# A change to a kernel

A Trainium2 kernel in raw Bass. Each change is traced through the code before it is run; then its result is given, and at the end why.

## The inputs

From the reference program:

~~~python
kernel_name = 'mk_conv_seq_d2_conv_nchw128_54ff0b'
~~~

The reference program's inputs, by name, type and shape:

~~~text
x: float32 [8, 128, 64, 64]
L0_conv_qkv_w: float32 [384, 128]
L0_conv_proj_w: float32 [128, 128]
L0_conv_attn_gn_g: float32 [128]
L0_conv_attn_gn_b: float32 [128]
L0_conv_he_dw_w: float32 [384, 1, 3, 3]
L0_conv_he_gn1_g: float32 [384]
L0_conv_he_gn1_b: float32 [384]
L0_conv_he_pw_w: float32 [384, 384]
L0_conv_he_gn2_g: float32 [384]
L0_conv_he_gn2_b: float32 [384]
L0_conv_alpha: float32 [1]
L0_conv_ffn_w1: float32 [256, 128]
L0_conv_ffn_gn1_g: float32 [256]
L0_conv_ffn_gn1_b: float32 [256]
L0_conv_ffn_w2: float32 [128, 256]
L0_conv_ffn_gn2_g: float32 [128]
L0_conv_ffn_gn2_b: float32 [128]
L1_conv_Wq: float32 [16, 128]
L1_conv_bq: float32 [16]
L1_conv_Wk: float32 [16, 128]
L1_conv_bk: float32 [16]
L1_conv_Wv: float32 [128, 128]
L1_conv_bv: float32 [128]
L1_conv_Wo: float32 [128, 128]
L1_conv_bo: float32 [128]
L1_conv_gamma: float32 [1]
~~~

## The kernel

This version passes the check below. Parts that the changes do not touch are left out, as marked.

~~~python
import concourse.bass as bass
from concourse import mybir
from contextlib import ExitStack
import numpy as np
B, C, H, W = 8, 128, 64, 64
N1 = H * W
HH = H // 2
N0 = HH * HH
NH, HD = 8, 16
KEEP = N0 // 2
NT = N0 // 128
PAIRS = NH // 2
R = 16
MT1 = N1 // 128
NCH = N1 // 512
TERMS = [(0, 0), (0, 1), (1, 0), (1, 1), (0, 2), (2, 0)]
KS = 16 * len(TERMS)
KA = KS + 3
COUNTS = 6
NA = 5
BISECT = 32
AIM = KEEP - 4
SLOPE = 6266.0
HALF = 0.02
V_AG, V_AB, V_H1G, V_H1B, V_H2G, V_H2B, V_F1G, V_F1B, V_F2G, V_F2B = 0, 1, 2, 5, 8, 11, 14, 16, 18, 19
V_BQK, V_BV, V_BO, V_ALPHA, V_GAMMA, NVEC = 20, 21, 22, 23, 24, 25
GN_CH = [4, 12, 12, 8, 4]
GN_BLK = [1, 3, 3, 2, 1]
GN_G = [V_AG, V_H1G, V_H2G, V_F1G, V_F2G]
GN_B = [V_AB, V_H1B, V_H2B, V_F1B, V_F2B]
GN_IND = [0, 1, 1, 4, 0]
class Chain:
    def __init__(self, eng, sem):
        self.eng, self.sem, self.n = eng, sem, 0
        eng.sem_clear(sem)
    def did(self, ins):
        self.n += 1
        ins.then_inc(self.sem, 1)
        return ins
    def wait(self):
        self.eng.wait_ge(self.sem, self.n)
    def link(self, ins):
        self.did(ins)
        self.wait()
def dwt_attention_kernel(nc, x, qkvT, projT, dw, pwT, w1T, w2T, qk1T, wv, woT, vec, cst, cstT, out,
                         images=B, taps=None):
    fp32, bf16, u32 = mybir.dt.float32, mybir.dt.bfloat16, mybir.dt.uint32
    ALU, ACT, AX = mybir.AluOpType, mybir.ActivationFunctionType, mybir.AxisListType
    ctx = ExitStack()
    with ctx:
        def sb(name, shape, dt=fp32):
            return ctx.enter_context(nc.sbuf_tensor(name, shape, dt))
        def sem(name):
            return ctx.enter_context(nc.semaphore(name))
        scr0 = nc.dram_tensor("scr0", [3, 2, 128, N0], bf16, kind="Internal").ap()
        scr1 = nc.dram_tensor("scr1", [3, 128, N0], bf16, kind="Internal").ap()
# ... lines 57 to 65 left out
        w_vo = sb("w_vo", [128, 128])
        vecs = sb("vecs", [128, NVEC])
        gbo = sb("gbo", [128, 1])
        cons = sb("cons", [128, 128 + 8 + 7 + 6 * 32])
        ident = cons[:, 0:128]
        headind = cons[:, 128:136]
        window = cons[:, 136:143]
        inds = cons[:, 143:].rearrange("p (k g) -> p k g", g=32)
        indT = sb("indT", [32, 6, 128])
        identb = sb("identb", [128, 128], bf16)
        mhalf = sb("mhalf", [128, 128])
        diag = sb("diag", [128, 27, 128])
        Xin = sb("Xin", [128, N1])
        X1 = sb("X1", [128, N1])
        arena = sb("arena", [128, 2 * NT, N0])
        QPKP = sb("QPKP", [128, 2, NH, N0], bf16)
        QP, KP = QPKP[:, 0], QPKP[:, 1]
        LL = sb("LL", [128, N0])
        PAD = sb("PAD", [128, 3, HH + 2, HH + 2])
        VT = sb("VT", [128, NT, NH, HD + 1])
        O = sb("O", [128, NT, NH, HD])
        JA = sb("JA", [128, 2, N0])
        JD = sb("JD", [128, 2, N0])
        SUM = sb("SUM", [128, 2, NT])
        CA = sb("CA", [128, 2, NT])
        CD = sb("CD", [128, 2, NT])
        TE = sb("TE", [128, 2, 2, NT])
        BR = sb("BR", [128, 2, 2, 2, NT])
        MK = sb("MK", [128, 2, 2, NT], u32)
        MK2 = sb("MK2", [128, 2, NT], u32)
        E2 = sb("E2", [128, 2, NT])
        DD = sb("DD", [128, 2, 2, NT])
        DR = sb("DR", [128, 2, NT])
        TN = sb("TN", [128, 2, NT])
        M8 = sb("M8", [128, 2, NT, 8])
        OH = sb("OH", [128, 2, NT, 7])
        PM = sb("PM", [128, 2, NT, 7])
        TS = sb("TS", [128, 2, NT])
        TR = sb("TR", [128, 2, NT])
        TP = sb("TP", [128, 2, 3, NT], bf16)
        TPT = sb("TPT", [24, 2, 128], bf16)
        FOUND = sb("FOUND", [128, 2, 1])
        FOUNDI = sb("FOUNDI", [1, 1], mybir.dt.int32)
        RO = sb("RO", [128, NT])
        SSM = sb("SSM", [128, 128])
        RN = sb("RN", [128, 128])
        BN = sb("BN", [128, 16, 6])
        MV = sb("MV", [128, 3, 2])
        ST = sb("ST", [128, 3, 2])
        GG = sb("GG", [32, 2])
        GV = sb("GV", [32, 2])
        SC = sb("SC", [128, 3])
        SH = sb("SH", [128, 3])
        SM = sb("SM", [128, 3])
        MX = sb("MX", [128, 4, NCH])
        MM = sb("MM", [128, 4])
        MR = sb("MR", [128, 4])
        MP = sb("MP", [128, 3, 4], bf16)
        MPT = sb("MPT", [12, 128], bf16)
        RD = sb("RD", [128, 4])
        JAb = JA[:, :, :].rearrange("p a n -> p (a n)").bitcast(bf16).rearrange("p (a n) -> p a n", n=N0)
        JDb = JD[:, :, :].rearrange("p a n -> p (a n)").bitcast(bf16).rearrange("p (a n) -> p a n", n=N0)
        flat = arena[:, :, :].rearrange("p a n -> p (a n)")
        DW = flat[:, 0:4 * N0].rearrange("p (k n) -> p k n", k=4)
        UU = flat[:, 4 * N0:8 * N0].rearrange("p (k n) -> p k n", k=4)
        SQ = flat[:, 8 * N0:10 * N0]
        QK = flat[:, 10 * N0:12 * N0]
        PT = flat[:, 12 * N0:15 * N0].bitcast(bf16).rearrange("p (a n) -> p a n", a=3)
        RE = flat[:, 0:2 * N0].rearrange("p (k c) -> p k c", c=128)
        OC = flat[:, 0:N0]
        Y = flat[:, N0:4 * N0].rearrange("p (k n) -> p k n", k=3)
        DL = flat[:, 4 * N0:8 * N0].rearrange("p (k n) -> p k n", k=4)
        IW = flat[:, 8 * N0:12 * N0].rearrange("p (k n) -> p k n", k=4)
        IX = flat[:, 12 * N0:16 * N0].rearrange("p (k n) -> p k n", k=4)
        HF = flat[:, 0:8 * N0].rearrange("p (o n) -> p o n", o=2)
        F2 = flat[:, 8 * N0:12 * N0]
        Q1 = flat[:, 12 * N0:13 * N0]
        PT1 = flat[:, 13 * N0:15 * N0].bitcast(bf16)[:, 0:3 * N0].rearrange("p (a n) -> p a n", a=3)
        V1 = flat[:, 0:MT1 * 129].rearrange("p (m c) -> p m c", c=129)
        P1 = flat[:, 5 * N0:7 * N0].rearrange("p (k n) -> p k n", n=512)
        ON = flat[:, 7 * N0:7 * N0 + 512].rearrange("p (i c) -> p i c", c=128)
        YO = flat[:, 8 * N0:9 * N0].rearrange("p (k n) -> p k n", n=512)
        QP1 = QPKP[:, 0].rearrange("p h n -> p (h n)")[:, 0:N1]
        KP1 = QPKP[:, 1].rearrange("p h n -> p (h n)")[:, 0:N1]
        PS = ctx.enter_context(nc.psum_tensor("PS", [128, 8, 512], fp32))
        def bank2(k):
            return PS[:, 2 * k:2 * k + 2, :].rearrange("p a n -> p (a n)")
        NWT = 13
        names = """w ws wvo cst xin dwt ll pad qk sq qkc ss ssm re rb qkn p0 r1 p1 p2 scrw qp v vt
          S eva evd t ca cd tp tt tpt qt st e p pv o apair dpair ot oc pj fnd fsum g1 g2 g3 g4 g5 dll cv y pw dl iw x1 xfree
          f1 hc ge f2 f2c f2n x2 q1 q1c p10 r11 p11 p12 scrw1 qp1 v1p v1c m mr mp mt mpt mq st1 e1 pv1 pvd on nt y1 out
          enda endd dset dimg dpr dch dgn pimg poolset""".split()
        s = {n: sem("s_" + n) for n in names}
        block = ctx.enter_context(nc.Block())
        @block.sync
        def _(sp):
            for dst, src in ((w_qkv, qkvT), (w_proj, projT), (w_dw, dw), (w_pw, pwT), (w_1, w1T), (w_2, w2T),
                             (w_qk1, qk1T), (w_v, wv), (w_oT, woT), (vecs, vec), (cons, cst), (indT, cstT)):
                sp.dma_start(dst[:], src).then_inc(s["w"], 16)
            with sp.Fori(0, images) as b:
                sp.wait_ge(s["xfree"], b + 1)
                sp.dma_start(Xin[:, :], x[bass.ds(b, 1)].rearrange("a c n -> c (a n)")).then_inc(s["xin"], 16)
                sp.wait_ge(s["p2"], b + 1)
                for a in range(3):
                    sp.dma_start(scr0[a].rearrange("q p n -> p q n"),
                                 PT[:, a, :].rearrange("p (q n) -> p q n", q=2)).then_inc(s["scrw"], 16)
                sp.wait_ge(s["scrw"], (b + 1) * 48)
                for j, (tq, tk) in enumerate(TERMS):
                    for w, (t, dst) in enumerate(((tq, QP), (tk, KP))):
                        sp.dma_start(dst[16 * j:16 * j + 16], scr0[t, w].rearrange("(h d) n -> d h n", d=HD))\
                            .then_inc(s["qp"], 16)
                with sp.Fori(0, PAIRS) as pr:
                    for hh in range(2):
                        sp.wait_ge(s["tpt"], (b * PAIRS + pr) * 2 + hh + 1)
                        for a in range(3):
                            sp.dma_start(QP[KS + a:KS + a + 1, bass.ds(pr * 2 + hh, 1), :].rearrange("p h (i n) -> p (h i) n", n=128),
                                         TPT[8 * a:8 * a + 8, hh, :]).then_inc(s["qt"], 16)
                sp.wait_ge(s["p12"], b + 1)
                for a in range(3):
                    sp.dma_start(scr1[a], PT1[:, a, :]).then_inc(s["scrw1"], 16)
                sp.wait_ge(s["scrw1"], (b + 1) * 48)
                for j, (tq, tk) in enumerate(TERMS):
                    for w, (t, dst) in enumerate(((tq, QP1), (tk, KP1))):
                        sp.dma_start(dst[16 * j:16 * j + 16].rearrange("p (j n) -> p j n", j=4),
                                     scr1[t].rearrange("(j s) n -> s j n", s=32)[16 * w:16 * w + 16]).then_inc(s["qp1"], 16)
                def max_rows(j, k):
                    sp.wait_ge(s["mpt"], k)
                    for a in range(3):
                        sp.dma_start(QP1[KS + a:KS + a + 1, bass.ds(j * 512, 512)].rearrange("p (i n) -> p i n", n=128),
                                     MPT[4 * a:4 * a + 4, :]).then_inc(s["mq"], 16)
                def store(j, k):
                    sp.wait_ge(s["y1"], k)
                    sp.dma_start(out[bass.ds(b, 1), :, bass.ds(j * 512, 512)].rearrange("a c n -> c (a n)"),
                                 YO[:, 0, :]).then_inc(s["out"], 16)
                max_rows(0, b * NCH + 1)
                with sp.Fori(0, NCH - 1) as j:
                    max_rows(j + 1, b * NCH + j + 2)
                    store(j, b * NCH + j + 1)
                store(NCH - 1, b * NCH + NCH)
            sp.wait_ge(s["out"], (images * NCH + 1) * 16)
        @block.tensor
        def _(pe):
            mm = nc.tensor.matmul
            def gn(b, g, n):
                pe.wait_ge(s["g1"], b * 5 + g + 1)
                for k in range(n):
                    last = mm(PS[0:32, 7, 0:2], inds[:, GN_IND[g] + k, :], ST[:, k, :], start=(k == 0), stop=(k == n - 1))
                last.then_inc(s["g2"], 1)
                pe.wait_ge(s["g4"], b * 5 + g + 1)
                for k in range(n):
                    last = mm(PS[:, 7, 8 + 2 * k:10 + 2 * k], indT[:, GN_IND[g] + k, :], GG[:, :], start=True, stop=True)
                last.then_inc(s["g5"], 1)
# ... lines 218 to 221 left out
            with pe.Fori(0, images) as b:
# ... lines 223 to 248 left out
                with pe.Fori(0, PAIRS) as pr:
                    P = b * PAIRS + pr
# ... lines 251 to 314 left out
                for k in range(16):
                    o, ch = divmod(k, 8)
                    if k >= 6:
                        pe.wait_ge(s["hc"], b * 16 + k - 5)
                    mm(PS[:, k % 6, :], w_1[:, 128 * o:128 * o + 128], X1[:, 512 * ch:512 * ch + 512],
                       start=True, stop=True).then_inc(s["f1"], 1)
                gn(b, 3, 2)
                for ch in range(8):
                    pe.wait_ge(s["ge"], b * 8 + 2 * (ch // 2) + 2)
                    if ch >= 6:
                        pe.wait_ge(s["f2c"], b * 8 + ch - 5)
                    for o in range(2):
                        last = mm(PS[:, ch % 6, :], w_2[:, o, :], HF[:, o, 512 * ch:512 * ch + 512], start=(o == 0), stop=(o == 1))
                    last.then_inc(s["f2"], 1)
                gn(b, 4, 1)
                pe.wait_ge(s["x2"], (b + 1) * 4)
                for j in range(4):
                    for h in range(2):
                        last = mm(PS[32 * j:32 * j + 32, h, :], w_qk1[:, :], X1[:, j * N0 + 512 * h:j * N0 + 512 * h + 512],
                                  start=True, stop=True, tile_position=(0, 32 * j))
                last.then_inc(s["q1"], 1)
                for k in range(8):
                    if k >= 4:
                        pe.wait_ge(s["v1c"], b * 8 + k - 3)
                    for m in range(4):
                        mt = 4 * k + m
                        last = mm(PS[:, 2 + k % 4, 128 * m:128 * m + 128], X1[:, 128 * mt:128 * mt + 128], w_vo[:, :],
                                  start=True, stop=True)
                    last.then_inc(s["v1p"], 1)
                pe.wait_ge(s["qp1"], (b + 1) * 192)
                pe.wait_ge(s["q1c"], b + 1)
                pe.wait_ge(s["v1c"], (b + 1) * 8)
                def maxima(j, k, base):
                    i, ch = divmod(k, NCH)
                    if k >= 3 or not isinstance(j, int):
                        pe.wait_ge(s["mr"], base + max(k - 2, 0))
                    mm(PS[:, k % 3, :], QP1[0:KS, bass.ds(j * 512 + 128 * i, 128)], KP1[0:KS, 512 * ch:512 * ch + 512],
                       start=True, stop=True).then_inc(s["m"], 1)
                def maxrow(k):
                    pe.wait_ge(s["mp"], k)
                    mm(PS[0:12, 3, 0:128], MP[:, :, :].rearrange("p a i -> p (a i)"), identb[:, :],
                       start=True, stop=True).then_inc(s["mt"], 1)
                def turn(k):
                    pe.wait_ge(s["on"], k)
                    for i in range(4):
                        last = mm(PS[:, 3, 128 * i:128 * i + 128], ON[:, i, :], ident, start=True, stop=True)
                    last.then_inc(s["nt"], 1)
                def chunk(j, more):
                    J = b * NCH + j
                    pe.wait_ge(s["mq"], (J + 1) * 48)
                    done = 0
                    for mt in range(MT1 + 1):
                        if mt < MT1:
                            if mt >= 2:
                                pe.wait_ge(s["e1"], J * MT1 + mt - 1)
                            mm(PS[:, 4 + mt % 2, :], KP1[0:KA, 128 * mt:128 * mt + 128], QP1[0:KA, bass.ds(j * 512, 512)],
                               start=True, stop=True).then_inc(s["st1"], 1)
                            if more:
                                while done < min(32, (mt + 1) * 4 // 3):
                                    maxima(j + 1, done, (J + 1) * 32)
                                    done += 1
                            if more and mt == 28:
                                maxrow(J + 2)
                        if mt >= 1:
                            m = mt - 1
                            pe.wait_ge(s["e1"], J * MT1 + m + 1)
                            if m == 0:
                                pe.wait_ge(s["on"], J + 1)
                            for i in range(4):
                                last = mm(PS[:, 6 + i // 2, 136 * (i % 2):136 * (i % 2) + 129], P1[:, m % 4, 128 * i:128 * i + 128],
                                          V1[:, m, :], start=(m == 0 and i % 2 == 0), stop=(m == MT1 - 1),
                                          skip_group_check=True)
                            last.then_inc(s["pv1"], 1)
                    if more:
                        pe.wait_ge(s["mpt"], J + 2)
                    turn(J + 2)
                for k in range(32):
                    maxima(0, k, b * NCH * 32)
                maxrow(b * NCH + 1)
                with pe.Fori(0, NCH - 1) as j:
                    chunk(j, True)
                chunk(NCH - 1, False)
        @block.scalar
        def _(act):
            A = nc.scalar.activation
            act.wait_ge(s["wvo"], 1)
            A(w_vo[:, :], PS[:, 0, 0:128], ACT.Copy).then_inc(s["ws"], 1)
            act.wait_ge(s["dset"], DSET)
            act.sem_inc(s["enda"], 1)
            act.sem_inc(s["apair"], 1)
            with act.Fori(0, images) as b:
                for k in range(4):
                    act.wait_ge(s["dwt"], b * 4 + k + 1)
                    if k == 0:
                        A(LL[:, :], UU[:, 0, :], ACT.Copy, scale=0.5).then_inc(s["ll"], 1)
                    else:
                        A(PAD[:, k - 1, 1:HH + 1, 1:HH + 1], UU[:, k, :].rearrange("p (y x) -> p y x", x=HH), ACT.Copy,
                          scale=0.5).then_inc(s["pad"], 1)
                act.wait_ge(s["qk"], b + 1)
                qk_ps = PS[:, 0:4, :].rearrange("p a n -> p (a n)")
                A(SQ, qk_ps, ACT.Square).then_inc(s["sq"], 1)
                A(QK, qk_ps, ACT.Copy).then_inc(s["qkc"], 1)
                act.wait_ge(s["v"], b + 1)
                for h in range(2):
                    last = A(VT[:, 4 * h:4 * h + 4, :, 0:HD], PS[:, h, :].rearrange("p (m h d) -> p m h d", h=NH, d=HD), ACT.Copy)
                last.then_inc(s["vt"], 1)
                act.wait_ge(s["qkn"], b + 1)
                A(PT[:, 0, :], QK, ACT.Copy).then_inc(s["p0"], 1)
                act.wait_ge(s["r1"], b + 1)
                A(PT[:, 1, :], QK, ACT.Copy).then_inc(s["p1"], 1)
                with act.Fori(0, PAIRS) as pr:
                    P = b * PAIRS + pr
# ... lines 427 to 440 left out
                    for hh in range(2):
                        act.wait_ge(s["tt"], P * 2 + hh + 1)
                        A(TPT[:, hh, :], PS[0:24, 7, 0:128], ACT.Copy).then_inc(s["tpt"], 1)
                        for mt in range(NT):
                            n = hh * NT + mt
                            act.wait_ge(s["st"], P * 2 * NT + n + 1)
                            if n >= 2:
                                act.wait_ge(s["p"], P * 2 * NT + n - 1)
                            A(JA[:, mt % 2, :], bank2(mt % 2), ACT.Exp, scale=0.25).then_inc(s["e"], 1)
                    act.wait_ge(s["e"], P * 2 * NT + 2 * NT)
                    act.sem_inc(s["apair"], 1)
                act.wait_ge(s["ot"], b + 1)
                A(OC, bank2(0), ACT.Copy).then_inc(s["oc"], 1)
                act.wait_ge(s["cst"], b * 5 + 2)
                for k in range(3):
                    A(Y[:, k, :], bank2(k), ACT.Silu, scale=SC[:, k:k + 1], bias=SH[:, k:k + 1]).then_inc(s["y"], 1)
                act.wait_ge(s["cst"], b * 5 + 3)
                for k in range(3):
                    A(DL[:, 1 + k, :], bank2(k), ACT.Identity, scale=SC[:, k:k + 1], bias=SH[:, k:k + 1]).then_inc(s["dl"], 1)
                for k in range(16):
                    o, ch = divmod(k, 8)
                    act.wait_ge(s["f1"], b * 16 + k + 1)
                    A(HF[:, o, 512 * ch:512 * ch + 512], PS[:, k % 6, :], ACT.Copy).then_inc(s["hc"], 1)
                act.wait_ge(s["cst"], b * 5 + 4)
                for q in range(4):
                    for o in range(2):
                        v = HF[:, o, N0 * q:N0 * q + N0]
                        A(v, v, ACT.Gelu, scale=SC[:, o:o + 1], bias=SH[:, o:o + 1]).then_inc(s["ge"], 1)
                for ch in range(8):
                    act.wait_ge(s["f2"], b * 8 + ch + 1)
                    A(F2[:, 512 * ch:512 * ch + 512], PS[:, ch % 6, :], ACT.Copy).then_inc(s["f2c"], 1)
                act.wait_ge(s["cst"], b * 5 + 5)
                for q in range(4):
                    v = F2[:, N0 * q:N0 * q + N0]
                    A(v, v, ACT.Identity, scale=SC[:, 0:1], bias=SH[:, 0:1]).then_inc(s["f2n"], 1)
                act.wait_ge(s["q1"], b + 1)
                A(Q1, bank2(0), ACT.Identity, bias=vecs[:, V_BQK:V_BQK + 1]).then_inc(s["q1c"], 1)
                act.wait_ge(s["q1c"], b + 1)
                A(PT1[:, 0, :], Q1, ACT.Copy).then_inc(s["p10"], 1)
                for k in range(8):
                    act.wait_ge(s["v1p"], b * 8 + k + 1)
                    A(V1[:, 4 * k:4 * k + 4, 0:128], PS[:, 2 + k % 4, :].rearrange("p (m c) -> p m c", c=128), ACT.Copy)\
                        .then_inc(s["v1c"], 1)
                    if k == 3:
                        act.wait_ge(s["r11"], b + 1)
                        A(PT1[:, 1, :], Q1, ACT.Copy).then_inc(s["p11"], 1)
                def maxrow(k):
                    act.wait_ge(s["mt"], k)
                    A(MPT[:, :], PS[0:12, 3, 0:128], ACT.Copy).then_inc(s["mpt"], 1)
                def chunk(j, more):
                    J = b * NCH + j
                    for mt in range(MT1):
                        act.wait_ge(s["st1"], J * MT1 + mt + 1)
                        act.wait_ge(s["pv1"], J * MT1 + mt + 1)
                        A(P1[:, mt % 4, :], PS[:, 4 + mt % 2, :], ACT.Exp, scale=0.25).then_inc(s["e1"], 1)
                        if more and mt == 28:
                            maxrow(J + 2)
                maxrow(b * NCH + 1)
                with act.Fori(0, NCH - 1) as j:
                    chunk(j, True)
                chunk(NCH - 1, False)
                act.wait_ge(s["e1"], (b + 1) * NCH * MT1)
                act.sem_inc(s["enda"], 1)
        @block.vector
        def _(dve):
            V = nc.vector
            def stats_to_channels(ch, g, b, n):
# ... lines 508 to 514 left out
                ch.link(V.tensor_tensor(GV[:, 0:1], GG[:, 1:2], GV[:, 0:1], ALU.subtract))
                V.tensor_scalar(GV[:, 0:1], GV[:, 0:1], 0.0, 1e-6, ALU.max, ALU.add).then_inc(s["g3"], 1)
                dve.wait_ge(s["g5"], b * 5 + g + 1)
                bc = PS[:, 7, 8:8 + 2 * n].rearrange("p (k t) -> p k t", t=2)
                ch.link(V.tensor_tensor(SC[:, 0:n], bc[:, :, 1], vecs[:, GN_G[g]:GN_G[g] + n], ALU.mult))
                ch.link(V.tensor_tensor(SM[:, 0:n], bc[:, :, 0], SC[:, 0:n], ALU.mult))
                V.tensor_tensor(SH[:, 0:n], vecs[:, GN_B[g]:GN_B[g] + n], SM[:, 0:n],
                                ALU.subtract).then_inc(s["cst"], 1)
                dve.wait_ge(s["cst"], b * 5 + g + 1)
            ch = Chain(dve, s["dset"])
            ch.did(V.memset(VT[:, :, :, HD:HD + 1], 1.0))
            ch.did(V.memset(QPKP[KS:KA, 1], 1.0))
            ch.did(V.memset(PAD[:, :, :, :], 0.0))
            ch.did(V.memset(mhalf[:, :], -0.5))
            dve.sem_inc(s["xfree"], 1)
            dve.sem_inc(s["endd"], 1)
            dve.sem_inc(s["dpair"], 1)
            dve.sem_inc(s["on"], 1)
            dve.sem_inc(s["pv1"], 4)
            dve.sem_inc(s["out"], 16)
            dve.wait_ge(s["w"], 16 * 12)
            ch.did(V.tensor_copy(identb[:, :], ident))
            for t in range(27):
                ch.did(V.tensor_scalar(diag[:, t, :], ident, w_dw[:, t:t + 1], None, ALU.mult))
            for c, n in ((V_AG, 2), (V_F2G, 2), (V_H2G, 6)):
                ch.did(V.tensor_scalar(vecs[:, c:c + n], vecs[:, c:c + n], 0.1, None, ALU.mult))
            ch.wait()
            ch.did(V.tensor_scalar(vecs[:, V_H2G:V_H2G + 6], vecs[:, V_H2G:V_H2G + 6], vecs[:, V_ALPHA:V_ALPHA + 1], None, ALU.mult))
            dve.wait_ge(s["ws"], 1)
            ch.link(V.tensor_tensor(gbo[:, :], PS[:, 1, 0:1], vecs[:, V_BO:V_BO + 1], ALU.add))
            ch.link(V.tensor_tensor(gbo[:, :], gbo[:, :], vecs[:, V_GAMMA:V_GAMMA + 1], ALU.mult))
            assert ch.n == DSET, ch.n
            with dve.Fori(0, images) as b:
                ch = Chain(dve, s["dimg"])
                dve.wait_ge(s["ss"], b + 1)
                V.tensor_scalar(SSM[:, :], PS[:, 4, 0:128], 1e-24, None, ALU.max).then_inc(s["ssm"], 1)
                dve.wait_ge(s["rb"], b + 1)
                dve.wait_ge(s["qkc"], b + 1)
                V.tensor_tensor(QK, QK, PS[:, 4:8, :].rearrange("p a n -> p (a n)"), ALU.mult).then_inc(s["qkn"], 1)
                dve.wait_ge(s["p0"], b + 1)
                V.tensor_tensor(QK, QK, PT[:, 0, :], ALU.subtract).then_inc(s["r1"], 1)
                dve.wait_ge(s["p1"], b + 1)
                V.tensor_tensor(PT[:, 2, :], QK, PT[:, 1, :], ALU.subtract).then_inc(s["p2"], 1)
                with dve.Fori(0, PAIRS) as pr:
                    P = b * PAIRS + pr
# ... lines 560 to 572 left out
                    def count(hh, k):
                        for i in range(NA, NT):
                            m = (2 * k + hh) * (NT - NA) + i - NA
                            if m >= 4:
                                dve.wait_ge(s["cd"], P * 2 * COUNTS * (NT - NA) + m - 3)
                            V.tensor_scalar(JDb[:, m % 4, :], arena[:, hh * NT + i, :], TE[:, hh, 0, i:i + 1], None,
                                            ALU.is_ge, ALU.add, accum_out=CD[:, hh, i:i + 1]).then_inc(s["cd"], 1)
                    def excess(hh, k):
                        dve.wait_ge(s["ca"], (P * 2 * COUNTS + 2 * k + hh + 1) * NA)
                        dve.wait_ge(s["cd"], (P * 2 * COUNTS + 2 * k + hh + 1) * (NT - NA))
                        cp.did(V.tensor_scalar(TE[:, hh, 1, 0:NA], CA[:, hh, 0:NA], -0.5, float(KEEP - AIM), ALU.mult, ALU.add))
                        cp.link(V.tensor_scalar(TE[:, hh, 1, NA:NT], CD[:, hh, NA:NT], float(-AIM), None, ALU.add))
# ... lines 585 to 610 left out
                    def top8(hh, i):
                        z = JD[:, i % 2, :]
                        cp.link(V.scalar_tensor_tensor(z, arena[:, hh * NT + i, :], TE[:, hh, 0, i:i + 1],
                                                       arena[:, hh * NT + i, :], ALU.is_ge, ALU.subtract, reverse1=True))
                        cp.did(V.max(M8[:, hh, i, :], z))
# ... lines 616 to 662 left out
                    def mask(hh, mt):
                        n = hh * NT + mt
                        dve.wait_ge(s["e"], P * 2 * NT + n + 1)
                        V.scalar_tensor_tensor(arena[:, n, :], bank2(mt % 2), 0.0, JA[:, mt % 2, :], ALU.is_ge, ALU.mult)\
                            .then_inc(s["p"], 1)
                    def heads_out(hh):
                        dve.wait_ge(s["pv"], P * 2 + hh + 1)
                        sums = PS[:, 6, 0:17 * NT].rearrange("p (i d) -> p i d", d=17)
                        cp.link(V.reciprocal(RO[:, :], sums[:, :, 16]))
                        V.tensor_tensor(O[:, :, bass.ds(pr * 2 + hh, 1), :].rearrange("p i h d -> p i (h d)"), sums[:, :, 0:16],
                                        RO[:, :].unsqueeze(2).to_broadcast([128, NT, 16]), ALU.mult).then_inc(s["o"], 1)
# ... lines 674 to 695 left out
                stats_to_channels(ch, 0, b, 1)
                V.tensor_scalar(DL[:, 0, :], bank2(1), SC[:, 0:1], SH[:, 0:1], ALU.mult, ALU.add).then_inc(s["dll"], 1)
                dve.wait_ge(s["dll"], b + 1)
                for g, src in ((1, "cv"), (2, "pw")):
# ... lines 700 to 716 left out
                for k in range(16):
                    o, c8 = divmod(k, 8)
                    dve.wait_ge(s["hc"], b * 16 + k + 1)
                    ch.did(V.bn_stats(BN[:, k, :], HF[:, o, 512 * c8:512 * c8 + 512]))
                ch.wait()
# ... lines 722 to 724 left out
                for k in range(8):
                    dve.wait_ge(s["f2c"], b * 8 + k + 1)
                    ch.did(V.bn_stats(BN[:, k, :], F2[:, 512 * k:512 * k + 512]))
                ch.wait()
                ch.did(V.bn_aggr(MV[:, 0, :], BN[:, 0:8, :].rearrange("p a s -> p (a s)")))
                stats_to_channels(ch, 4, b, 1)
                for q in range(4):
                    dve.wait_ge(s["f2n"], b * 4 + q + 1)
                    v = X1[:, N0 * q:N0 * q + N0]
                    V.tensor_tensor(v, v, F2[:, N0 * q:N0 * q + N0], ALU.add).then_inc(s["x2"], 1)
                ch.did(V.memset(V1[:, :, 128:129], 1.0))
                dve.wait_ge(s["p10"], b + 1)
                V.tensor_tensor(Q1, Q1, PT1[:, 0, :], ALU.subtract).then_inc(s["r11"], 1)
                dve.wait_ge(s["p11"], b + 1)
                V.tensor_tensor(PT1[:, 2, :], Q1, PT1[:, 1, :], ALU.subtract).then_inc(s["p12"], 1)
                ch.wait()
                def maxima(k, base):
                    i, c8 = divmod(k, NCH)
                    dve.wait_ge(s["m"], base + k + 1)
                    V.reduce_max(MX[:, i, c8:c8 + 1], PS[:, k % 3, :], AX.X).then_inc(s["mr"], 1)
                def parts(cc, base):
                    dve.wait_ge(s["mr"], base + 32)
                    cc.link(V.tensor_reduce(MM[:, :], MX[:, :, :], AX.X, ALU.max))
                    cc.link(V.tensor_scalar(MP[:, 0, :], MM[:, :], -1.0, None, ALU.mult))
                    cc.link(V.scalar_tensor_tensor(MR[:, :], MM[:, :], -1.0, MP[:, 0, :], ALU.mult, ALU.subtract))
                    cc.link(V.tensor_copy(MP[:, 1, :], MR[:, :]))
                    V.tensor_tensor(MP[:, 2, :], MR[:, :], MP[:, 1, :], ALU.subtract).then_inc(s["mp"], 1)
                def chunk(j, more):
                    J = b * NCH + j
                    cc = Chain(dve, s["dch"])
                    if more:
                        for k in range(32):
                            maxima(k, (J + 1) * 32)
                        parts(cc, (J + 1) * 32)
                    dve.wait_ge(s["pv1"], (J + 1) * MT1 + 4)
                    sums = PS[:, 6:8, 0:272].rearrange("p k (i c) -> p k i c", c=136)
                    rd = RD[:, :].rearrange("p (k i) -> p k i", i=2)
                    cc.link(V.reciprocal(rd, sums[:, :, :, 128]))
                    cc.link(V.tensor_scalar(RD[:, :], RD[:, :], vecs[:, V_GAMMA:V_GAMMA + 1], None, ALU.mult))
                    for i in range(4):
                        last = V.tensor_scalar(ON[:, i, :], sums[:, i // 2, i % 2, 0:128], RD[:, i:i + 1], None, ALU.mult)
                    last.then_inc(s["on"], 1)
                    dve.wait_ge(s["nt"], J + 1)
                    dve.wait_ge(s["out"], (J + 1) * 16)
                    V.scalar_tensor_tensor(YO[:, 0, :], PS[:, 3, :], gbo[:, 0:1], X1[:, bass.ds(j * 512, 512)],
                                           ALU.add, ALU.add).then_inc(s["y1"], 1)
                c0 = Chain(dve, s["dch"])
                for k in range(32):
                    maxima(k, b * NCH * 32)
                parts(c0, b * NCH * 32)
                with dve.Fori(0, NCH - 1) as j:
                    chunk(j, True)
                chunk(NCH - 1, False)
                dve.wait_ge(s["y1"], (b + 1) * NCH)
                dve.sem_inc(s["endd"], 1)
        @block.gpsimd
        def _(pool):
            G = nc.gpsimd
            TT = G.tensor_tensor
            pool.wait_ge(s["dset"], DSET)
            def power(b, g):
                pool.wait_ge(s["g3"], b * 5 + g + 1)
                TT(GG[:, 1:2], GV[:, 0:1], mhalf[0:32, 0:1], ALU.pow).then_inc(s["g4"], 1)
            with pool.Fori(0, images) as b:
                pool.sem_clear(s["pimg"])
                pool.wait_ge(s["xin"], (b + 1) * 16)
                pool.wait_ge(s["endd"], b + 1)
                pool.wait_ge(s["enda"], b + 1)
                v = Xin[:, :].rearrange("p (y a x c) -> p y a x c", a=2, x=HH, c=2)
                x1, x2, x3, x4 = v[:, :, 0, :, 0], v[:, :, 1, :, 0], v[:, :, 0, :, 1], v[:, :, 1, :, 1]
                d = [DW[:, k, :].rearrange("p (y x) -> p y x", x=HH) for k in range(4)]
                TT(d[0], x1, x2, ALU.add).then_inc(s["pimg"], 1)
                TT(d[1], x3, x4, ALU.add).then_inc(s["pimg"], 1)
                TT(d[2], x2, x1, ALU.subtract).then_inc(s["pimg"], 1)
                TT(d[3], x4, x3, ALU.subtract).then_inc(s["pimg"], 1)
                pool.wait_ge(s["pimg"], 4)
                for k, (p, q, op) in enumerate(((0, 1, ALU.add), (1, 0, ALU.subtract), (2, 3, ALU.add), (3, 2, ALU.subtract))):
                    TT(UU[:, k, :], DW[:, p, :], DW[:, q, :], op).then_inc(s["dwt"], 1)
                pool.wait_ge(s["dwt"], (b + 1) * 4)
                pool.wait_ge(s["ssm"], b + 1)
                TT(RN[:, :], SSM[:, :], mhalf[:, :], ALU.pow).then_inc(s["pimg"], 1)
                pool.wait_ge(s["pimg"], 5)
                G.tensor_copy(RE.rearrange("p k (h d) -> p (k h) d", d=HD),
                              RN[:, :].unsqueeze(2).to_broadcast([128, 128, HD])).then_inc(s["re"], 1)
                power(b, 0)
                power(b, 1)
                power(b, 2)
                pool.wait_ge(s["dll"], b + 1)
                pool.wait_ge(s["dl"], (b + 1) * 3)
                for k, (p, q, op) in enumerate(((0, 1, ALU.subtract), (0, 1, ALU.add), (2, 3, ALU.subtract), (2, 3, ALU.add))):
                    TT(IW[:, k, :], DL[:, p, :], DL[:, q, :], op).then_inc(s["pimg"], 1)
                pool.wait_ge(s["pimg"], 9)
                for k, (p, q, op) in enumerate(((0, 2, ALU.subtract), (0, 2, ALU.add), (1, 3, ALU.subtract), (1, 3, ALU.add))):
                    TT(IX[:, k, :], IW[:, p, :], IW[:, q, :], op).then_inc(s["iw"], 1)
                power(b, 3)
                power(b, 4)
DSET = 38
_SHAPE = (B, C, H, W)
def laid_out(inputs):
    f = {k: np.asarray(v) for k, v in inputs.items()}
    L0 = {k[8:]: v for k, v in f.items() if k.startswith("L0_conv_")}
    L1 = {k[8:]: v for k, v in f.items() if k.startswith("L1_conv_")}
    c = np.ascontiguousarray
    def cols(v):
        return v.reshape(-1, 128).T
    bqk = np.tile(np.concatenate([L1["bq"], L1["bk"]]), 4).reshape(128, 1)
    vec = np.concatenate([
        cols(L0["attn_gn_g"]), cols(L0["attn_gn_b"]), cols(L0["he_gn1_g"]), cols(L0["he_gn1_b"]),
        cols(L0["he_gn2_g"]), cols(L0["he_gn2_b"]), cols(L0["ffn_gn1_g"]), cols(L0["ffn_gn1_b"]),
        cols(L0["ffn_gn2_g"]), cols(L0["ffn_gn2_b"]), bqk, cols(L1["bv"]), cols(L1["bo"]),
        np.broadcast_to(L0["alpha"].reshape(1, 1), (128, 1)), np.broadcast_to(L1["gamma"].reshape(1, 1), (128, 1))], axis=1)
    p = np.arange(128)
    ind = np.zeros((128, 6, 32), np.float32)
    for k, (blk, per) in enumerate(((0, 4), (0, 12), (1, 12), (2, 12), (0, 8), (1, 8))):
        ind[p, k, (blk * 128 + p) // per] = 1
    head = np.zeros((128, 8), np.float32)
    head[p, p // HD] = 1
    win = np.broadcast_to(3 - np.arange(7, dtype=np.float32) - 0.25, (128, 7))
    cst = np.concatenate([np.eye(128, dtype=np.float32), head, win, ind.reshape(128, -1)], axis=1)
    return {
        "x": c(f["x"].reshape(B, C, N1)), "qkvT": c(L0["qkv_w"].T), "projT": c(L0["proj_w"].T),
        "dw": c(L0["he_dw_w"].reshape(3, 128, 9).transpose(1, 0, 2).reshape(128, 27)),
        "pwT": c(L0["he_pw_w"].T.reshape(3, 128, 384).transpose(1, 0, 2)), "w1T": c(L0["ffn_w1"].T),
        "w2T": c(L0["ffn_w2"].T.reshape(2, 128, 128).transpose(1, 0, 2)),
        "qk1T": c(np.concatenate([L1["Wq"], L1["Wk"]]).T), "wv": c(L1["Wv"]), "woT": c(L1["Wo"].T),
        "vec": c(vec), "cst": c(cst), "cstT": c(ind.transpose(2, 1, 0)),
    }
def kernel(**inputs):
    import concourse.bacc as _bacc
    from concourse.bass_utils import run_bass_kernel_spmd as _run
    nc = _bacc.Bacc("TRN2", target_bir_lowering=False, num_devices=1)
    arrays = laid_out(inputs)
    args = [nc.dram_tensor(f"in_{k}", a.shape, mybir.dt.float32, kind="ExternalInput").ap() for k, a in arrays.items()]
    out = nc.dram_tensor("out_0", (B, C, N1), mybir.dt.float32, kind="ExternalOutput").ap()
    dwt_attention_kernel(nc, *args, out)
    r = _run(nc, [{f"in_{k}": a for k, a in arrays.items()}], core_ids=[0])
    return r.results[0]["out_0"].reshape(_SHAPE)
~~~

## The check

Each version is built for the chip and then run in the instruction-level simulator with its race detector on. The run must end, and the outputs must be finite and agree with the reference within bounds. A version can fail by a data race, a semaphore race, a deadlock, NaN or inf, wrong values, a read of memory that it has not written, or a refusal by the build. The simulator fills memory that was never written with NaN and refuses most reads of bytes that still belong to an earlier tile.

## Change 1, to the kernel above

~~~diff
--- before.py
+++ after.py
@@ -74,6 +74,7 @@
         indT = sb("indT", [32, 6, 128])
         identb = sb("identb", [128, 128], bf16)
         mhalf = sb("mhalf", [128, 128])
+        ones = sb("ones", [128, 128])
         diag = sb("diag", [128, 27, 128])
         Xin = sb("Xin", [128, N1])
         X1 = sb("X1", [128, N1])
@@ -122,7 +123,6 @@
         MR = sb("MR", [128, 4])
         MP = sb("MP", [128, 3, 4], bf16)
         MPT = sb("MPT", [12, 128], bf16)
-        RD = sb("RD", [128, 4])
         JAb = JA[:, :, :].rearrange("p a n -> p (a n)").bitcast(bf16).rearrange("p (a n) -> p a n", n=N0)
         JDb = JD[:, :, :].rearrange("p a n -> p (a n)").bitcast(bf16).rearrange("p (a n) -> p a n", n=N0)
         flat = arena[:, :, :].rearrange("p a n -> p (a n)")
@@ -141,9 +141,10 @@
         F2 = flat[:, 8 * N0:12 * N0]
         Q1 = flat[:, 12 * N0:13 * N0]
         PT1 = flat[:, 13 * N0:15 * N0].bitcast(bf16)[:, 0:3 * N0].rearrange("p (a n) -> p a n", a=3)
-        V1 = flat[:, 0:MT1 * 129].rearrange("p (m c) -> p m c", c=129)
-        P1 = flat[:, 5 * N0:7 * N0].rearrange("p (k n) -> p k n", n=512)
-        ON = flat[:, 7 * N0:7 * N0 + 512].rearrange("p (i c) -> p i c", c=128)
+        V1 = flat[:, 0:MT1 * 128].rearrange("p (m c) -> p m c", c=128)
+        P1 = flat[:, 4 * N0:8 * N0].rearrange("p (k n) -> p k n", n=512)
+        DN = flat[:, 9 * N0:10 * N0].rearrange("p (k n) -> p k n", n=512)
+        UN = flat[:, 10 * N0:11 * N0].rearrange("p (k n) -> p k n", n=512)
         YO = flat[:, 8 * N0:9 * N0].rearrange("p (k n) -> p k n", n=512)
         QP1 = QPKP[:, 0].rearrange("p h n -> p (h n)")[:, 0:N1]
         KP1 = QPKP[:, 1].rearrange("p h n -> p (h n)")[:, 0:N1]
@@ -153,7 +154,7 @@
         NWT = 13
         names = """w ws wvo cst xin dwt ll pad qk sq qkc ss ssm re rb qkn p0 r1 p1 p2 scrw qp v vt
           S eva evd t ca cd tp tt tpt qt st e p pv o apair dpair ot oc pj fnd fsum g1 g2 g3 g4 g5 dll cv y pw dl iw x1 xfree
-          f1 hc ge f2 f2c f2n x2 q1 q1c p10 r11 p11 p12 scrw1 qp1 v1p v1c m mr mp mt mpt mq st1 e1 pv1 pvd on nt y1 out
+          f1 hc ge f2 f2c f2n x2 q1 q1c p10 r11 p11 p12 scrw1 qp1 v1p v1c m mr mp mt mpt mq st1 e1 pv1 da db dn un y1 out
           enda endd dset dimg dpr dch dgn pimg poolset""".split()
         s = {n: sem("s_" + n) for n in names}
         block = ctx.enter_context(nc.Block())
@@ -346,7 +347,7 @@
                 pe.wait_ge(s["v1c"], (b + 1) * 8)
                 def maxima(j, k, base):
                     i, ch = divmod(k, NCH)
-                    if k >= 3 or not isinstance(j, int):
+                    if k >= 3 or not isinstance(j, int) or j > 0:
                         pe.wait_ge(s["mr"], base + max(k - 2, 0))
                     mm(PS[:, k % 3, :], QP1[0:KS, bass.ds(j * 512 + 128 * i, 128)], KP1[0:KS, 512 * ch:512 * ch + 512],
                        start=True, stop=True).then_inc(s["m"], 1)
@@ -354,12 +355,13 @@
                     pe.wait_ge(s["mp"], k)
                     mm(PS[0:12, 3, 0:128], MP[:, :, :].rearrange("p a i -> p (a i)"), identb[:, :],
                        start=True, stop=True).then_inc(s["mt"], 1)
-                def turn(k):
-                    pe.wait_ge(s["on"], k)
-                    for i in range(4):
-                        last = mm(PS[:, 3, 128 * i:128 * i + 128], ON[:, i, :], ident, start=True, stop=True)
-                    last.then_inc(s["nt"], 1)
-                def chunk(j, more):
+                def totals(J):
+                    pe.wait_ge(s["da"], (J + 1) * 24 + 6)
+                    pe.wait_ge(s["db"], (J + 1) * 8 + 2)
+                    for k in range(2):
+                        last = mm(PS[:, 7, :], ones[:, :], DN[:, k, :], start=(k == 0), stop=(k == 1))
+                    last.then_inc(s["dn"], 1)
+                def chunk(j, first, more):
                     J = b * NCH + j
                     pe.wait_ge(s["mq"], (J + 1) * 48)
                     done = 0
@@ -369,6 +371,8 @@
                                 pe.wait_ge(s["e1"], J * MT1 + mt - 1)
                             mm(PS[:, 4 + mt % 2, :], KP1[0:KA, 128 * mt:128 * mt + 128], QP1[0:KA, bass.ds(j * 512, 512)],
                                start=True, stop=True).then_inc(s["st1"], 1)
+                            if mt == 1 and not first:
+                                totals(J - 1)
                             if more:
                                 while done < min(32, (mt + 1) * 4 // 3):
                                     maxima(j + 1, done, (J + 1) * 32)
@@ -379,26 +383,21 @@
                             m = mt - 1
                             pe.wait_ge(s["e1"], J * MT1 + m + 1)
                             if m == 0:
-                                pe.wait_ge(s["on"], J + 1)
-                            for i in range(4):
-                                last = mm(PS[:, 6 + i // 2, 136 * (i % 2):136 * (i % 2) + 129], P1[:, m % 4, 128 * i:128 * i + 128],
-                                          V1[:, m, :], start=(m == 0 and i % 2 == 0), stop=(m == MT1 - 1),
-                                          skip_group_check=True)
-                            last.then_inc(s["pv1"], 1)
-                    if more:
-                        pe.wait_ge(s["mpt"], J + 2)
-                    turn(J + 2)
+                                pe.wait_ge(s["un"], J + 1)
+                            mm(PS[:, 6, :], V1[:, m, :], P1[:, m % 8, :], start=(m == 0), stop=(m == MT1 - 1)).then_inc(s["pv1"], 1)
                 for k in range(32):
                     maxima(0, k, b * NCH * 32)
                 maxrow(b * NCH + 1)
-                with pe.Fori(0, NCH - 1) as j:
-                    chunk(j, True)
-                chunk(NCH - 1, False)
+                chunk(0, True, True)
+                with pe.Fori(1, NCH - 1) as j:
+                    chunk(j, False, True)
+                chunk(NCH - 1, False, False)
+                totals(b * NCH + NCH - 1)
         @block.scalar
         def _(act):
             A = nc.scalar.activation
             act.wait_ge(s["wvo"], 1)
-            A(w_vo[:, :], PS[:, 0, 0:128], ACT.Copy).then_inc(s["ws"], 1)
+            A(w_vo[:, :], PS[:, 0, 0:128], ACT.Identity, scale=vecs[:, V_GAMMA:V_GAMMA + 1]).then_inc(s["ws"], 1)
             act.wait_ge(s["dset"], DSET)
             act.sem_inc(s["enda"], 1)
             act.sem_inc(s["apair"], 1)
@@ -492,7 +491,11 @@
                     for mt in range(MT1):
                         act.wait_ge(s["st1"], J * MT1 + mt + 1)
                         act.wait_ge(s["pv1"], J * MT1 + mt + 1)
-                        A(P1[:, mt % 4, :], PS[:, 4 + mt % 2, :], ACT.Exp, scale=0.25).then_inc(s["e1"], 1)
+                        if mt % 4 == 3:
+                            act.wait_ge(s["db"], J * 8 + mt // 4 + 1)
+                        else:
+                            act.wait_ge(s["da"], J * 24 + mt // 4 * 3 + mt % 4 + 1)
+                        A(P1[:, mt % 8, :], PS[:, 4 + mt % 2, :], ACT.Exp, scale=0.25).then_inc(s["e1"], 1)
                         if more and mt == 28:
                             maxrow(J + 2)
                 maxrow(b * NCH + 1)
@@ -526,11 +529,15 @@
             ch.did(V.memset(QPKP[KS:KA, 1], 1.0))
             ch.did(V.memset(PAD[:, :, :, :], 0.0))
             ch.did(V.memset(mhalf[:, :], -0.5))
+            ch.did(V.memset(ones[:, :], 1.0))
             dve.sem_inc(s["xfree"], 1)
             dve.sem_inc(s["endd"], 1)
             dve.sem_inc(s["dpair"], 1)
-            dve.sem_inc(s["on"], 1)
-            dve.sem_inc(s["pv1"], 4)
+            dve.sem_inc(s["un"], 1)
+            dve.sem_inc(s["dn"], 1)
+            dve.sem_inc(s["pv1"], 8)
+            dve.sem_inc(s["da"], 6)
+            dve.sem_inc(s["db"], 2)
             dve.sem_inc(s["out"], 16)
             dve.wait_ge(s["w"], 16 * 12)
             ch.did(V.tensor_copy(identb[:, :], ident))
@@ -732,7 +739,6 @@
                     dve.wait_ge(s["f2n"], b * 4 + q + 1)
                     v = X1[:, N0 * q:N0 * q + N0]
                     V.tensor_tensor(v, v, F2[:, N0 * q:N0 * q + N0], ALU.add).then_inc(s["x2"], 1)
-                ch.did(V.memset(V1[:, :, 128:129], 1.0))
                 dve.wait_ge(s["p10"], b + 1)
                 V.tensor_tensor(Q1, Q1, PT1[:, 0, :], ALU.subtract).then_inc(s["r11"], 1)
                 dve.wait_ge(s["p11"], b + 1)
@@ -749,32 +755,53 @@
                     cc.link(V.scalar_tensor_tensor(MR[:, :], MM[:, :], -1.0, MP[:, 0, :], ALU.mult, ALU.subtract))
                     cc.link(V.tensor_copy(MP[:, 1, :], MR[:, :]))
                     V.tensor_tensor(MP[:, 2, :], MR[:, :], MP[:, 1, :], ALU.subtract).then_inc(s["mp"], 1)
-                def chunk(j, more):
+                def add_den(J, m):
+                    dve.wait_ge(s["e1"], J * MT1 + m + 1)
+                    if m == 7:
+                        dve.wait_ge(s["dn"], J + 1)
+                        V.tensor_tensor(DN[:, 1, :], P1[:, 3, :], P1[:, 7, :], ALU.add).then_inc(s["db"], 2)
+                    elif m > 7:
+                        dve.wait_ge(s["db"], J * 8 + m // 4 + 2)
+                        V.tensor_tensor(DN[:, 1, :], DN[:, 1, :], P1[:, m % 8, :], ALU.add).then_inc(s["db"], 1)
+                def lift(J):
+                    dve.wait_ge(s["pv1"], (J + 1) * MT1 + 8)
+                    V.tensor_copy(UN[:, 0, :], PS[:, 6, :]).then_inc(s["un"], 1)
+                def finish(cc, j):
+                    J = b * NCH + j
+                    dve.wait_ge(s["dn"], J + 2)
+                    cc.link(V.reciprocal(UN[:, 1, :], PS[:, 7, :]))
+                    dve.wait_ge(s["un"], J + 2)
+                    cc.link(V.tensor_tensor(UN[:, 1, :], UN[:, 0, :], UN[:, 1, :], ALU.mult))
+                    dve.wait_ge(s["out"], (J + 1) * 16)
+                    V.scalar_tensor_tensor(YO[:, 0, :], UN[:, 1, :], gbo[:, 0:1],
+                                           X1[:, bass.ds(j * 512, 512)], ALU.add, ALU.add).then_inc(s["y1"], 1)
+                def chunk(j, first, more):
                     J = b * NCH + j
                     cc = Chain(dve, s["dch"])
+                    if not first:
+                        lift(J - 1)
+                    for k in range(32):
+                        if more:
+                            maxima(k, (J + 1) * 32)
+                        if k == 1 and not first:
+                            finish(cc, j - 1)
+                        if k in (12, 18, 23, 28):
+                            add_den(J, {12: 7, 18: 11, 23: 15, 28: 19}[k])
                     if more:
-                        for k in range(32):
-                            maxima(k, (J + 1) * 32)
                         parts(cc, (J + 1) * 32)
-                    dve.wait_ge(s["pv1"], (J + 1) * MT1 + 4)
-                    sums = PS[:, 6:8, 0:272].rearrange("p k (i c) -> p k i c", c=136)
-                    rd = RD[:, :].rearrange("p (k i) -> p k i", i=2)
-                    cc.link(V.reciprocal(rd, sums[:, :, :, 128]))
-                    cc.link(V.tensor_scalar(RD[:, :], RD[:, :], vecs[:, V_GAMMA:V_GAMMA + 1], None, ALU.mult))
-                    for i in range(4):
-                        last = V.tensor_scalar(ON[:, i, :], sums[:, i // 2, i % 2, 0:128], RD[:, i:i + 1], None, ALU.mult)
-                    last.then_inc(s["on"], 1)
-                    dve.wait_ge(s["nt"], J + 1)
-                    dve.wait_ge(s["out"], (J + 1) * 16)
-                    V.scalar_tensor_tensor(YO[:, 0, :], PS[:, 3, :], gbo[:, 0:1], X1[:, bass.ds(j * 512, 512)],
-                                           ALU.add, ALU.add).then_inc(s["y1"], 1)
+                    for m in (23, 27, 31):
+                        add_den(J, m)
                 c0 = Chain(dve, s["dch"])
                 for k in range(32):
                     maxima(k, b * NCH * 32)
                 parts(c0, b * NCH * 32)
-                with dve.Fori(0, NCH - 1) as j:
-                    chunk(j, True)
-                chunk(NCH - 1, False)
+                chunk(0, True, True)
+                with dve.Fori(1, NCH - 1) as j:
+                    chunk(j, False, True)
+                chunk(NCH - 1, False, False)
+                lift(b * NCH + NCH - 1)
+                c1 = Chain(dve, s["dch"])
+                finish(c1, NCH - 1)
                 dve.wait_ge(s["y1"], (b + 1) * NCH)
                 dve.sem_inc(s["endd"], 1)
         @block.gpsimd
@@ -818,7 +845,21 @@
                     TT(IX[:, k, :], IW[:, p, :], IW[:, q, :], op).then_inc(s["iw"], 1)
                 power(b, 3)
                 power(b, 4)
-DSET = 38
+                with pool.Fori(0, NCH) as j:
+                    J = b * NCH + j
+                    n = 0
+                    for m in range(MT1):
+                        if m % 4 == 3:
+                            continue
+                        pool.wait_ge(s["e1"], J * MT1 + m + 1)
+                        if m == 1:
+                            pool.wait_ge(s["dn"], J + 1)
+                            TT(DN[:, 0, :], P1[:, 0, :], P1[:, 1, :], ALU.add).then_inc(s["da"], 2)
+                        elif m > 1:
+                            pool.wait_ge(s["da"], J * 24 + n + 6)
+                            TT(DN[:, 0, :], DN[:, 0, :], P1[:, m % 8, :], ALU.add).then_inc(s["da"], 1)
+                        n += 1
+DSET = 39
 _SHAPE = (B, C, H, W)
 def laid_out(inputs):
     f = {k: np.asarray(v) for k, v in inputs.items()}
~~~

### Trace

1. The diff, in order.
- `ones` [128,128] is added and `RD` removed.
- `V1` shrinks to 128 columns (flat 0..4·N0). `P1` becomes 8 slots of 512 (4..8·N0). `DN` (9..10·N0) and `UN` (10..11·N0) are new, and `ON` goes.
- Semaphores: `pvd on nt` go; `da db dn un` come.
- PE: `maxima` gets `or j > 0`. `turn` is replaced by `totals` (bank 7). PV becomes one matmul into bank 6. Chunk 0 is peeled from the loop.
- ACT: `w_vo` is scaled by gamma; waits on `da`/`db` are added before Exp.
- DVE: new initial increments, `add_den`, `lift`, `finish`; the V1 ones memset is removed.
- Pool: a loop that adds into `DN[:, 0]`. `DSET` becomes 39.

2. Space. Printed tensors come to about 198,700 B per partition: arena 65536, QPKP 32768, Xin and X1 32768, JA and JD 16384, PAD 13872, diag 13824, the rest small. The nine weight tensors, declared in the left-out lines, have shapes implied by their inputs: about 9,960 B. The old sum is about 208,700 B against about 208 KiB usable. The change adds 512 − 16 = 496 B, giving about 209,200 B. Some 3,800 B remain, enough for 32-byte rounding of about 70 tensors.

3. `DSET`. Memsets 5, `identb` 1, diag 27, the 0.1 scalings 3, alpha 1, gbo 2: total 39. `assert ch.n == DSET` holds.

4. Gamma in `w_vo`. Does ACT read `vecs` before its DMA lands? ACT waits only `wvo`, whose PE lines are left out. `gbo` is built from `PS[:, 1, 0:1]`, which holds the projected value bias, and that bias sits only in `vecs`. The PE therefore needed `vecs` before `wvo`. The DVE setup rewrites columns 0-1, 18-19 and 8-13, never column 24. `gbo` still gets its gamma, so the output is gamma·(PV/den) + gbo + X1, as before.

5. Pool's `da`, starting at 6. For J=0: m=0 only waits and sets n=1. m=1 adds 2, giving 8. m=2 (n=2) waits 0+2+6=8, met. The last, m=30 (n=23), waits 29 and makes 30. `totals(0)` waits 24+6=30. Middle chunk J=3 starts at 78 and ends at 102 = 4·24+6. In-place adds are separated by completion waits, as the Trainium skill's GPSIMD page asks where data crosses cores; here each core even keeps its own partitions. All operands are SBUF.

6. DVE's `db`, starting at 2. m=7 adds 2 → 4; m=11 waits 2+2=4 → 5; and so on; m=31 waits 9 → 10. `totals(0)` waits 8+2=10. The next chunk shifts by 8. Both counts agree.

7. Can ACT overwrite a `P1` slot still being read? For mt=8 (n=6) it waits `da` ≥ 7; Pool reaches 8 only after adding slots 0 and 1. For mt=9 it waits 8. For mt=11 it waits `db` ≥ 3, reached by the m=7 add that reads slots 3 and 7. mt=19 waits 5, which the m=11 add gives. In chunk J=1, mt=0 waits 25: 6+19, the add of m=24, slot 0's last user. The PE reader: `pv1` starts at 8, and mt=8 waits 9, the matmul of m=0. All three readers are held.

8. `dn` and bank 7. It starts at 1; `totals(J)` makes it J+2. `finish` of chunk J waits J+2, and the first DN writers of chunk J (Pool m=1, DVE m=7) wait J+1, so totals of J-1 has finished reading DN. Does `totals(J)` overwrite bank 7 while `reciprocal` of J-1 reads it? That reciprocal is linked in DVE chunk J at k=1, before `add_den(J, 31)`, whose `db` value `totals(J)` needs. Ordered.

9. `un` and bank 6. It starts at 1, and `lift(J)` makes it J+2. PE chunk J at m=0 waits J+1, the lift of J-1. `lift(J)` waits `pv1` ≥ (J+1)·32+8, every matmul of chunk J. `finish` waits `un` J+2 before reading `UN[:, 0]`. Its reciprocal and multiply are linked, so the next `lift` cannot meet a pending read. The output [128 channels, 512] is exactly one bank, with `start` only at m=0, so the skill's whole-bank clearing by a first matmul harms no neighbour.

10. `maxima` peeled for j=0. `maxima(1, k)` has an int first argument; without `j > 0`, k<3 would skip the wait. With it, k=0..2 wait `base`, all earlier reductions. Chunk 0's own first maxima write banks 0-2 after `q1c` and `v1c`.

11. Deadlock between DVE and PE. PE chunk J: mt=0 issues maxima 0; at mt=1 `totals(J-1)` comes before maxima 1. DVE does `lift(J-1)`, maxima 0 and 1, then `finish`, needing a `dn` already issued on PE. `totals` needs Pool and `add_den(31)` of the previous chunk, neither waiting on this one. Next, k=12 is issued at mt=9 ((10·4)//3=13), and `add_den(7)` needs `e1` of m=7, which PE passed. k=18 comes at mt=14 and needs m=11; k=23 at mt=17 and needs m=15; k=28 at mt=21 and needs m=19. ACT needs those adds only at mt=19, 23 and 27. Add m=23 follows `parts`, whose last maximum is issued at mt=23, and ACT needs it at mt=31. The `maxrow` at mt=28 needs `parts`, already reachable.

12. SP side. `max_rows(j+1)` precedes `store(j)`, and `store(j)` needs `finish(j)` inside DVE chunk j+1. PE chunk j+1 needs only `max_rows(j+1)`, issued earlier; chunk j+2's rows follow that store. `finish(j)` waits `out` for store j-1, already issued. The last chunk ends with `totals`, `lift`, `finish`, then `y1`. The cycle does not close.

13. Removed waits. The `mpt` wait before `turn` protected bank 3 from being rewritten under ACT. With `turn` gone, the next bank 3 writer is a later `maxrow`, after PE's `mq` wait, which SP issues only after `mpt`.

14. Aliasing. `P1` covers HF's second half: ACT writes it after `f2`, the last HF readers. `DN` and `UN` lie in F2, last read by DVE for `x2`; PE waits `x2` before anything leading to `e1`. `V1` (0..4·N0) no longer needs column 128. At the image end, Pool's `UU` writes over `P1` wait `endd`, behind `y1`, `dn`, `da`, `db` and `pv1`. `YO` has not moved, and its wait on `out` stays.

15. `ones` is written before `dset`; `totals` reaches it only after DVE's `db` adds. Summing partitions of DN[:,0] (24 tiles) and DN[:,1] (8 tiles) covers all 32 key tiles, and an all-ones stationary operand gives the total on each channel partition. Values agree up to fp32 rounding. The Chain on `dch` is cleared only after each link was waited for.

16. Weighing. No fault survives. The riskiest new access is ACT's rewriting of a `P1` slot read by PE, Pool and DVE, closed by the `pv1`, `da` and `db` waits before Exp. The forecast is a pass; the residual doubt lies in left-out lines and the tightened SBUF.

Verdict before the run: it passes the check (chance of passing: 88 in 100).

### Result

The version passed the check. It also gave the right result on a Trainium2 chip.

## Why change 1 passed

A near version deadlocked:

~~~text
DeadlockException: Deadlock detected!
simulate(): machine quiescent with 13 timeline(s) still parked — deadlock:
  Core 0: PE waits for DVE, DVE waits for ACT, ACT waits for PE.
  The program has branches, so an instruction said to be still to come may never run.
  Core 0: PE is stuck at I-1492 (Matmult, kernel.py:352): s_mr (Sem177) is 53 and must be >= 54. DVE I-4560 (TensorReduce, kernel.py:750) adds 1 on each pass of its loop, and DVE is stuck in that loop at I-4800; 95 more instructions would add to it.
[cut]
~~~

From that version to this one:

~~~diff
--- before.py
+++ after.py
@@ -786,9 +786,10 @@
                         if k == 1 and not first:
                             finish(cc, j - 1)
-                        if k >= 4 and k % 4 == 0:
-                            add_den(J, k - 1)
+                        if k in (12, 18, 23, 28):
+                            add_den(J, {12: 7, 18: 11, 23: 15, 28: 19}[k])
                     if more:
                         parts(cc, (J + 1) * 32)
-                    add_den(J, 31)
+                    for m in (23, 27, 31):
+                        add_den(J, m)
                 c0 = Chain(dve, s["dch"])
                 for k in range(32):
~~~

The delicate point is the interleaving in DVE's `chunk`. `add_den(J, m)` waits for `e1` of tile m, while PE issues maxima ahead of later scores and each `maxima` waits for `mr` to reach `base + max(k - 2, 0)`. The rule, from the code: when DVE stops at an add, PE must still be able to issue the `st1` of that m without further reductions.

The near version adds m = k − 1. At k=20 it waits for m=19, with 21 reductions done, so `s_mr` is 32+21 = 53. Before `st1` of mt=19, PE at mt=18 must issue maxima up to (19·4)//3 = 25, that is k=24, which needs 32+22 = 54. The message prints just these numbers. DVE's wait at I-4800 is likely that `e1` wait; ACT waits for PE.

`if k in (12, 18, 23, 28)` with m = 7, 11, 15, 19 prevents it: maxima 12, 18, 23 and 28 are issued at mt = 9, 14, 17 and 21, each past its m, so the score is already issued. The adds are not too late either: ACT needs them at mt = 11, 19, 23 and 27 (m=7 also covers 15). Tiles 23, 27 and 31 come after `parts`, when PE no longer needs a reduction.

The trace in hindsight. Step 11 decided it: it set each add's tile against the mt at which PE issues that maximum, and its figures recount correctly, as do the `da`, `db`, `dn` and slot counts in steps 5 to 9. Its list of when ACT needs the adds, "only at mt=19, 23 and 27", leaves out mt=11, where ACT needs the m=7 add; that add comes at mt=9, so the conclusion is unchanged. One statement fails. Step 13 says "the next bank 3 writer is a later `maxrow`"; after an image's last `maxrow` it is the next image's matmuls, for example `PS[:, k % 6, :]`. The `mq` wait of the last chunk still comes first, so the conclusion stands. Step 2 inferred the weight tensors' shapes, and step 4 inferred PE's wait on `vecs`, from left-out lines; the passing run settles the space doubt and shows no race there in the simulator. The separate chip run gave the right result.

To carry over. When adds on one engine are interleaved with a ring of matmuls and reductions, check for each add that the tile it waits for is issued without needing a reduction that comes after the add, and that the add comes before its slot is needed again.
